# Cross-attention followed by a top-two mixture-of-experts feed-forward layer

A Trainium2 kernel in raw Bass, and a series of changes to it. Each change is traced through the code, then its result is given.

The kernel gives each engine its own instruction stream and orders the streams only with counted semaphores, which `reach` awaits at `i * per + k`. In the attention part the tensor engine makes keys, queries, scores and weighted sums in fixed PSUM banks. The scalar engine takes the high halves and the exponentials, the vector engine the low halves, row maxima and normalisation, and the gpsimd engine lays out keys and values. A prologue starts the pipeline, and `batch` then runs once for each of four batches with four head groups in each, the middle two in a device loop. Later parts route each token to two experts, run shared and routed feed-forward tiles, scatter the results to DRAM and add them back.

## The inputs

The reference program's inputs, by name, type and shape:

~~~text
x: float32 [4, 512, 128]
ctx_1024: float32 [4, 154, 128]
mask_SxS2_ik0: int32 [512, 154]
L0_xattn_Wq: float32 [128, 128]
L0_xattn_bq: float32 [128]
L0_xattn_Wk: float32 [128, 128]
L0_xattn_bk: float32 [128]
L0_xattn_Wv: float32 [128, 128]
L0_xattn_bv: float32 [128]
L0_xattn_Wo: float32 [128, 128]
L0_xattn_bo: float32 [128]
L0_ffn_Wg: float32 [128, 16]
L0_ffn_W1: float32 [16, 128, 256]
L0_ffn_b1: float32 [16, 256]
L0_ffn_W11: float32 [16, 128, 256]
L0_ffn_b11: float32 [16, 256]
L0_ffn_W2: float32 [16, 256, 128]
L0_ffn_b2: float32 [16, 128]
L0_ffn_Ws1: float32 [128, 512]
L0_ffn_bs1: float32 [512]
L0_ffn_Ws11: float32 [128, 512]
L0_ffn_bs11: float32 [512]
L0_ffn_Ws2: float32 [512, 128]
L0_ffn_bs2: float32 [128]
~~~

## The kernel

This version passes the check below. Parts that the changes do not touch are left out, as marked.

~~~python
from contextlib import ExitStack
import concourse.bass as bass
from concourse import mybir
ALU = mybir.AluOpType
ACT = mybir.ActivationFunctionType
AX = mybir.AxisListType
F32 = mybir.dt.float32
F32R = mybir.dt.float32r
BF16 = mybir.dt.bfloat16
I32 = mybir.dt.int32
U32 = mybir.dt.uint32
P = 128
B, S, D = 4, 512, 128
NH, DK = 16, 8
SK = 154
SKP = 160
NG, HG = 4, 4
NE, H = 16, 256
NX = 18
NT = B * S // P
QT = S // P
TOK = B * S
EPS = 1e-5
MASKED = -float(2 ** 100)
BIG = 1e30
TILES = 2 * TOK // P + NE
SLOTS = TILES * P
XW = D + 2
TB = 8
NB = 3 * NE
C_ID = 0
C_MQ = 128
C_MK = 129
C_SELM = 130
C_SELO = 134
C_EPS = 138
C_DESC = 139
C_UP = 155
C_T128 = 283
C_LT = 299
C_TILE = 555
C_SPARE = C_TILE + TILES
C_DEST = C_SPARE + TILES
C_QUAD = C_DEST + 2 * NT
C_PART = C_QUAD + HG
C_EXP = C_PART + 3
C_END = C_EXP + NE
V_BQ, V_BK, V_B1, V_B11, V_BS2 = 0, 4, 8, 44, 80
V_END = 81
NPRE = 14
CW = SKP + P
BW = 2 * H + D
WE = 2 * H + 2 * D
RP = 10
LAG = 4
class Chain:
    def __init__(self, eng, sem):
        self.eng, self.sem, self.base, self.i, self.per, self.k = eng, sem, 0, 0, 0, 0
    def then(self, ins):
        self.k += 1
        ins.then_inc(self.sem, 1)
        self.eng.wait_ge(self.sem, self.i * self.per + (self.base + self.k))
    def enter(self, i, per, first):
        self.base, self.i, self.per, self.k = self.base + self.k - first * per, i, per, 0
    def leave(self, end):
        assert self.k == self.per, (self.k, self.per)
        self.base, self.i, self.per, self.k = self.base + end * self.per, 0, 0, 0
def reach(eng, sem, i, per, k):
    if isinstance(i, int) and i * per + k <= 0:
        return
    eng.wait_ge(sem, i * per + k)
def first_of(i):
    return isinstance(i, int) and i == 0
def apart(eng, passed):
    eng.sem_inc(passed, 1)
def build(nc, x, ctx_t, wq, wk, wv, wo, mask_q, mask_k, mask_kl, bias_cols, bv_rows, bo_rows, wg, b_rows,
          w_ffn, consts, out):
    stack = ExitStack()
    with stack:
        def sb(name, shape, dt=F32):
            return stack.enter_context(nc.sbuf_tensor(name, shape, dt))
        def sem(name):
            return stack.enter_context(nc.semaphore(name))
        slot_dram = nc.dram_tensor("slot_rows", (SLOTS, XW), F32, kind="Internal").ap()
        result_dram = nc.dram_tensor("result_rows", (2 * TOK + SLOTS, D), F32, kind="Internal").ap()
# ... lines 86 to 96 left out
        def sa(name, shape, dt=F32):
            return attention.enter_context(nc.sbuf_tensor(name, shape, dt))
        sa("weights_before", [P, NPRE, 2, WE])
        wo_s, bvr, ctx_s = sa("wo_s", [P, D]), sa("bvr", [P, D]), sa("ctx_s", [P, B, CW])
        identb, repb = sa("identb", [P, P], BF16), sa("repb", [32, HG, 32], BF16)
        mq_b, mk_b, mkl_b = sa("mq_b", [P, QT, SK], BF16), sa("mk_b", [P, S], BF16), sa("mkl_b", [32, S], BF16)
        wq_hi, wq_lo = sa("wq_hi", [P, NG * P], F32R), sa("wq_lo", [P, NG * P], F32R)
        wk_hi, wk_lo = sa("wk_hi", [P, NG * P], F32R), sa("wk_lo", [P, NG * P], F32R)
        wv_hi, wv_lo = sa("wv_hi", [P, D], F32R), sa("wv_lo", [P, D], F32R)
        mbq, mbk = sa("mbq", [P, NG]), sa("mbk", [P, NG])
        mpad = sa("mpad", [P, 2, QT, P])
        vx, vl = sa("vx", [P, NH, 32]), sa("vl", [P, NG, HG, 32])
        setup = ExitStack()
        def ss(name, shape, dt=F32):
            return setup.enter_context(nc.sbuf_tensor(name, shape, dt))
        bor = ss("bor", [P, D])
        wq_raw, wk_raw, wv_raw = ss("wq_raw", [P, NG * P]), ss("wk_raw", [P, NG * P]), ss("wv_raw", [P, D])
        mq_raw, mk_raw, mkl_raw = ss("mq_raw", [P, QT, SK], I32), ss("mk_raw", [P, S], I32), ss("mkl_raw", [32, S], I32)
        key_on = ss("key_on", [P, QT, SK])
        row_any, row_inv, row_nan = ss("row_any", [P, QT]), ss("row_inv", [P, QT]), ss("row_nan", [P, QT])
        xn = ss("xn", [P, NT, D])
        setup.close()
        c_hi, c_lo = sa("c_hi", [P, CW], F32R), sa("c_lo", [P, CW], F32R)
        k_part, k_stack = sa("k_part", [P, NG, SKP], F32R), sa("k_stack", [P, NG, SKP])
        ks, ksl = sa("ks", [P, NH, SKP], F32R), sa("ksl", [P, NG, HG, 32], F32R)
        v_all = sa("v_all", [P, 2, D])
        q_part, qs = sa("q_part", [P, 2, S], F32R), sa("qs", [P, NG, S], F32R)
        pf = sa("pf", [P, RP, S])
        o_s = sa("o_s", [P, S])
        rinv = sa("rinv", [P, QT, HG])
        on, on_t = sa("on", [P, QT, D]), sa("on_t", [P, S])
        attention.close()
        w = sb("w", [P, NX, 2, WE], F32R)
# ... lines 130 to 142 left out
        def sh(name, shape, dt=F32):
            return shared.enter_context(nc.sbuf_tensor(name, shape, dt))
# ... lines 145 to 153 left out
        ps = stack.enter_context(nc.psum_tensor("ps", [P, 8, 512], F32))
        Q_, M_, KS_, ST_, O_, T_ = 0, 1, 2, 4, 6, 7
        CNT_, RANK_, AB_ = 2, 3, 4
        TX_, E_, TH_, Y_ = 0, 2, 4, 6
# ... lines 158 to 179 left out
        def _(sp):
# ... lines 181 to 215 left out
            for c in range(B):
                for k in range(2):
                    rows = result_dram[k * TOK + c * S:k * TOK + c * S + S, :].rearrange("(t p) d -> p t d", p=P)
                    sp.dma_start(xr[k][:, QT * c:QT * c + QT, 0:D], rows).then_inc(ld_r[c], 16)
            for c in range(B):
                sp.wait_ge(out_done, c + 1)
                sp.dma_start(out[:, QT * c:QT * c + QT, :], xs[:, QT * c:QT * c + QT, :]).then_inc(stored, 16)
            sp.wait_ge(zeroed, 16)
            sp.wait_ge(stored, 16 * B)
        @block.vector
        def _(dve):
# ... lines 227 to 242 left out
            def split_x(rnd):
                for c in range(4):
                    dve.wait_ge(xhi_done, 4 * (rnd - 1) + c + 1)
                    dve.tensor_tensor(x_lo[:, c * S:(c + 1) * S], ps[:, c, :],
                                      x_hi[:, c * S:(c + 1) * S].bitcast(F32), ALU.subtract).then_inc(xlo_done, 1)
            dve.memset(mpad[:, :, :, :], 0.0)
            dve.memset(vx[:, :, :], 0.0)
            dve.memset(vl[:, :, :, :], 0.0)
            dve.memset(one_b[:, :], 1.0)
            link(dve.memset(zero[:, :], 0.0))
            dve.memset(vx[:, :, DK:DK + 1], 1.0)
            for j in range(HG):
                last = dve.memset(vl[32 * j:32 * j + 32, :, j, DK:DK + 1], 1.0)
            last.then_inc(cleared, 1)
# ... lines 257 to 261 left out
            dve.tensor_copy(identb[:, :], ident)
            dve.tensor_copy(repb[:, :, :], cst[0:32, 0:32].unsqueeze(1).to_broadcast([32, HG, 32]))
            dve.tensor_scalar(mbq[:, :], vec[:, V_BQ:V_BQ + NG], cst[:, C_MQ:C_MQ + 1], None, ALU.mult)
            dve.tensor_scalar(mbk[:, :], vec[:, V_BK:V_BK + NG], cst[:, C_MK:C_MK + 1], None, ALU.mult)
# ... lines 266 to 274 left out
            link(dve.tensor_scalar(key_on[:, :, :], mq_raw[:, :, :], 0.0, None, ALU.not_equal))
            link(dve.tensor_reduce(row_any[:, :], key_on[:, :, :], AX.X, ALU.max))
            link(dve.reciprocal(row_inv[:, :], row_any[:, :]))
            link(dve.tensor_tensor(row_nan[:, :], row_any[:, :], row_inv[:, :], ALU.mult))
            link(dve.tensor_scalar(row_nan[:, :], row_nan[:, :], -1.0, None, ALU.add))
            for q in range(QT):
                rows = xs[:, :, :].rearrange("p (b q) d -> p b q d", q=QT)[:, :, q, :]
                last = dve.scalar_tensor_tensor(out=rows, in0=rows, scalar=row_nan[:, q:q + 1],
                                                in1=bor[:, :].unsqueeze(1).to_broadcast([P, B, D]),
                                                op0=ALU.add, op1=ALU.add)
            last.then_inc(consts_done, 1)
            split_x(1)
            def key_stack(b, m):
                reach(dve, k_part_done, b, 4, m + 1)
                reach(dve, ks_done, b, 16, 4 * m + 4 - 16)
                dve.scalar_tensor_tensor(out=k_stack[:, m % 4, :], in0=ps[:, Q_, 0:SKP],
                                         scalar=vec[:, V_BK + m % 4:V_BK + m % 4 + 1], in1=k_part[:, m % 4, :].bitcast(F32),
                                         op0=ALU.add, op1=ALU.subtract).then_inc(k_stack_done, 1)
            def q_stack(b, m):
                reach(dve, q_part_done, b, 4, m + 1)
                reach(dve, st_mm, b, 20, 5 * m + 5 - 20)
                dve.scalar_tensor_tensor(out=qs[:, m % 4, :], in0=ps[:, Q_, :],
                                         scalar=vec[:, V_BQ + m % 4:V_BQ + m % 4 + 1], in1=q_part[:, m % 2, :].bitcast(F32),
                                         op0=ALU.add, op1=ALU.subtract).then_inc(qs_done, 1)
            def row_max(b, m, q):
                for a in range(2):
                    reach(dve, smax_mm, b, 32, 8 * m + 2 * q + a + 1)
                    dve.tensor_reduce(mpad[:, m % 2, q, 96 + 2 * a:98 + 2 * a],
                                      ps[:, KS_ + a, 0:2 * SK].rearrange("p (c k) -> p c k", c=2),
                                      AX.X, ALU.max, negate=True).then_inc(max_done, 1)
            def normalize(b, m):
                reach(dve, ot_mm, b, 4, m + 1)
                if m % 4 == 0:
                    reach(dve, ont_mm, b, 1, m // 4)
                o = ps[:, T_, :].rearrange("p (q j c) -> p q j c", q=QT, j=HG)
                dve.reciprocal(rinv[:, :, :], o[:, :, :, DK]).then_inc(rinv_done, 1)
                reach(dve, rinv_done, b, 4, m + 1)
                dve.tensor_tensor(on[:, :, 32 * (m % 4):32 * (m % 4) + 32].rearrange("p q (j d) -> p q j d", d=DK),
                                  o[:, :, :, 0:DK], rinv[:, :, :].unsqueeze(3).to_broadcast([P, QT, HG, DK]),
                                  ALU.mult).then_inc(on_done, 1)
            def context_low(b, nb):
                reach(dve, ctx_hi_done, b, 1, nb + 1)
                dve.tensor_tensor(c_lo[:, :], ctx_s[:, bass.ds(b + nb, 1), :].rearrange("p a n -> p (a n)"),
                                  c_hi[:, :].bitcast(F32), ALU.subtract).then_inc(ctx_split, 1)
            def value_rows(b, nb):
                reach(dve, v_mm, b, 1, nb + 1)
                reach(dve, vx_done, b, 4, 4 * nb)
                reach(dve, vl_done, b, 4, 4 * nb)
                dve.tensor_tensor(v_all[:, :, :], ps[:, M_, 0:2 * D].rearrange("p (a n) -> p a n", a=2),
                                  bvr[:, :].unsqueeze(1).to_broadcast([P, 2, D]), ALU.add).then_inc(v_done, 1)
            def add_attention(b, nb):
                reach(dve, x1_mm, b, 1, nb + 1)
                tiles = bass.ds((b + nb) * QT, QT)
                dve.tensor_tensor(xs[:, tiles, :], ps[:, T_, :].rearrange("p (q d) -> p q d", q=QT), xs[:, tiles, :],
                                  ALU.add).then_inc(x1_done, 1)
            def batch(b, last=False):
                for g in range(NG):
                    next1, next2 = not last or g + 1 < NG, not last or g + 2 < NG
                    if next1:
                        row_max(b, g + 1, 1)
                    if g == 3 and not last:
                        value_rows(b, 1)
                    if next2:
                        key_stack(b, g + 2)
                    if next1:
                        row_max(b, g + 1, 2)
                        row_max(b, g + 1, 3)
                    if g == 1 and not first_of(b):
                        add_attention(b, -1)
                    if g == 1 and not last:
                        context_low(b, 1)
                    if next2:
                        q_stack(b, g + 2)
                    if g or not first_of(b):
                        normalize(b, g - 1)
                    if next2:
                        row_max(b, g + 2, 0)
            context_low(0, 0)
            key_stack(0, 0)
            q_stack(0, 0)
            row_max(0, 0, 0)
            key_stack(0, 1)
            row_max(0, 0, 1)
            row_max(0, 0, 2)
            q_stack(0, 1)
            row_max(0, 0, 3)
            value_rows(0, 0)
            row_max(0, 1, 0)
            batch(0)
            with dve.Fori(1, B - 1) as b:
                batch(b)
            batch(B - 1, last=True)
            normalize(B - 1, NG - 1)
            add_attention(B - 1, 0)
            dve.wait_ge(x1_done, B)
            norm(xs, xr[0], 2)
            split_x(2)
            dve.wait_ge(lg_mm, 1)
            link(dve.tensor_copy(lg[:, :, :], ps[:, CNT_, 0:NT * NE].rearrange("p (t e) -> p t e", e=NE)))
            def row(v):
                return v[:, :].unsqueeze(2).to_broadcast([P, NT, NE])
            desc = cst[:, C_DESC:C_DESC + NE].unsqueeze(1).to_broadcast([P, NT, NE])
            def first_max(of, m, one):
                link(dve.tensor_reduce(m[:, :], of[:, :, :], AX.X, ALU.max))
                link(dve.tensor_tensor(one[:, :, :], of[:, :, :], row(m), ALU.is_equal))
                link(dve.tensor_tensor(one[:, :, :], one[:, :, :], desc, ALU.mult))
                link(dve.tensor_reduce(mi[:, :], one[:, :, :], AX.X, ALU.max))
                link(dve.tensor_tensor(one[:, :, :], row(mi), desc, ALU.is_equal))
            first_max(lg, m1, one1)
            link(dve.scalar_tensor_tensor(out=top[:, :, :], in0=one1[:, :, :], scalar=-BIG, in1=lg[:, :, :],
                                          op0=ALU.mult, op1=ALU.add))
            first_max(top, m2, one2)
# ... lines 387 to 394 left out
            link(dve.tensor_reduce(count[:, :], ps[:, CNT_, 0:NT * NE].rearrange("p (t e) -> p e t", e=NE),
                                   AX.X, ALU.add))
            full = [P, NE, NE]
            link(dve.tensor_tensor(scr[:, 0:NE, :], count[:, :].unsqueeze(2).to_broadcast(full),
                                   cst[:, C_T128:C_T128 + NE].unsqueeze(1).to_broadcast(full), ALU.is_gt))
            link(dve.tensor_reduce(tiles[:, :], scr[:, 0:NE, :], AX.X, ALU.add))
            link(dve.tensor_tensor(scr[:, 0:NE, :], tiles[:, :].unsqueeze(1).to_broadcast(full),
                                   cst[:, C_LT:C_LT + NE * NE].rearrange("p (a c) -> p a c", c=NE), ALU.mult))
            link(dve.tensor_reduce(first_tile[:, :], scr[:, 0:NE, :], AX.X, ALU.add))
            link(dve.scalar_tensor_tensor(out=top[:, :, :], in0=first_tile[:, :].unsqueeze(1).to_broadcast([P, NT, NE]),
                                          scalar=float(P),
                                          in1=ps[:, RANK_, 0:NT * NE].rearrange("p (t e) -> p t e", e=NE),
                                          op0=ALU.mult, op1=ALU.add))
            for k, one in enumerate((one1, one2)):
                link(dve.tensor_tensor(scr2[:, :, :], one[:, :, :], top[:, :, :], ALU.mult))
                link(dve.tensor_reduce(slot_f[:, k, :], scr2[:, :, :], AX.X, ALU.add))
            dve.wait_ge(copied, 1)
            for k in range(2):
# ... lines 413 to 417 left out
            link(dve.tensor_tensor(scr[0:1, :, :], cst[0:1, C_TILE:C_TILE + TILES].unsqueeze(2).to_broadcast(grid),
                                   end_tile[0:1, :].unsqueeze(1).to_broadcast(grid), ALU.is_ge))
            link(dve.tensor_reduce(te_f[:, :], scr[0:1, :, :], AX.X, ALU.add))
            dve.tensor_scalar(te[:, :], te_f[:, :], float(NE - 1), float(NX - NE), ALU.min, ALU.add)
            for of, row_ in ((first_tile, first_row), (end_tile, end_row)):
                link(dve.tensor_tensor(scr2[0:NB, 0, :], of[0:NB, :], cst[0:NB, C_EXP:C_EXP + NE], ALU.mult))
                link(dve.tensor_reduce(row_[:, :], scr2[0:NB, 0, :], AX.X, ALU.add))
            tile_row = cst[0:NB, C_TILE:C_TILE + TILES]
            link(dve.tensor_scalar(from_row[:, :], tile_row, first_row[:, 0:1], None, ALU.is_ge))
            dve.scalar_tensor_tensor(out=tile_one[:, :], in0=tile_row, scalar=end_row[:, 0:1], in1=from_row[:, :],
                                     op0=ALU.is_lt, op1=ALU.mult).then_inc(tile_known, 1)
            def linear_half(k):
                u = k % 4
                dve.wait_ge(b_mm, k + 1)
                dve.wait_ge(silu_done, k + 1)
                reach(dve, hlo_done, 0, 0, k - 3)
                dve.scalar_tensor_tensor(out=f_h[:, k % 4, :], in0=ps[:, AB_ + 2 * (k % 2) + 1, :],
                                         scalar=vec[:, V_B11 + u:V_B11 + u + 1], in1=f_s[:, k % 2, :],
                                         op0=ALU.add, op1=ALU.mult).then_inc(h_done, 1)
            def h_low(k):
                dve.wait_ge(hhi_done, k + 1)
                reach(dve, w2_mm, 0, 0, k - 3)
                dve.tensor_tensor(h_lo[:, k % 4, :], f_h[:, k % 4, :], h_hi[:, k % 4, :].bitcast(F32),
                                  ALU.subtract).then_inc(hlo_done, 1)
            def add_shared(c):
                dve.wait_ge(ytt_mm, c + 1)
                rows = xs[:, QT * c:QT * c + QT, :]
                dve.tensor_tensor(rows, ps[:, c % 2, :].rearrange("p (q d) -> p q d", q=QT), rows,
                                  ALU.add).then_inc(x2_done, 1)
# ... lines 447 to 453 left out
            def meta(i, g):
                reach(dve, ld_g[g], i, 16, 16)
                dve.tensor_copy(gate[:, 4 * g:4 * g + 4].unsqueeze(2), xg[:, g, :, D:D + 1])
                dve.tensor_tensor(dest[:, 4 * g:4 * g + 4].unsqueeze(2), xg[:, g, :, D + 1:D + 2],
                                  cst[:, bass.ds(i * TB + (C_SPARE + 4 * g), 4)].unsqueeze(2),
                                  ALU.add).then_inc(meta_done, 1)
            def x_low(i, g):
                reach(dve, xghi_done, i, 2, g + 1)
                reach(dve, e_mm, i, TB, 4 * g - 4)
                dve.tensor_tensor(xg_lo[:, g % 2, :], ps[:, TX_ + g % 2, :], xg_hi[:, g % 2, :].bitcast(F32),
                                  ALU.subtract).then_inc(xglo_done, 1)
            def hidden(i, k):
                reach(dve, esilu_done, i, TB, k + 1)
                reach(dve, th_mm, i, TB, k - 1)
                dve.tensor_tensor(e_h[:, k % 2, :], ps[:, E_ + k % 2, H:2 * H], e_s[:, k % 2, :],
                                  ALU.mult).then_inc(eh_done, 1)
            def hidden_low(i, k):
                reach(dve, ehi_done, i, TB, k + 1)
                reach(dve, ey_mm, i, TB, k - 1)
                dve.tensor_tensor(e_lo[:, k % 2, :], ps[:, TH_ + k % 2, 0:H], e_hi[:, k % 2, :].bitcast(F32),
                                  ALU.subtract).then_inc(elo_done, 1)
            def result(i, k):
                reach(dve, ey_mm, i, TB, k + 1)
                reach(dve, returned[k % 4], i, 32, 16 * (k // 4))
                reach(dve, meta_done, i, 2, k // 4 + 1)
                dve.tensor_scalar(yo[:, k % 4, :], ps[:, Y_ + k % 2, 0:D], gate[:, k % TB:k % TB + 1], None,
                                  ALU.mult).then_inc(yo_done, 1)
            def tiles_of(i, last=False):
                for k in range(TB):
                    hidden(i, k)
# ... lines 484 to 502 left out
            for c in range(B):
                dve.wait_ge(ld_r[c], 32)
                rows = xs[:, QT * c:QT * c + QT, :]
                link(dve.tensor_tensor(rows, rows, xr[0][:, QT * c:QT * c + QT, 0:D], ALU.add))
                dve.tensor_tensor(rows, rows, xr[1][:, QT * c:QT * c + QT, 0:D], ALU.add).then_inc(out_done, 1)
        @block.gpsimd
        def _(pool):
            def key_stacks(b, m):
# ... lines 511 to 519 left out
                pool.tensor_copy(ksl[:, m % 4, :, :],
                                 ks[:, HG * (m % 4):HG * (m % 4) + HG, P:SKP].bitcast(F32)).then_inc(ksl_done, 1)
            def values(b, m):
                reach(pool, v_done, b, 1, m // 4 + 1)
                reach(pool, pv_mm, b, 20, 5 * m + 5 - 20)
                apart(pool, pool_passed)
                cols = slice(32 * (m % 4), 32 * (m % 4) + 32)
                pool.tensor_copy(vx[:, HG * (m % 4):HG * (m % 4) + HG, 0:DK],
                                 v_all[:, 0, cols].rearrange("p (h d) -> p h d", d=DK)).then_inc(vx_done, 1)
                pool.tensor_tensor(vl[:, m % 4, :, 0:DK],
                                   v_all[:, 1, cols].rearrange("p (j d) -> p j d", d=DK),
                                   cst[:, C_QUAD:C_QUAD + HG].unsqueeze(2).to_broadcast([P, HG, DK]),
                                   ALU.mult).then_inc(vl_done, 1)
            def split_weights(b, k):
# ... lines 534 to 539 left out
                pool.tensor_tensor(lo, w_raw[:, k % 2, :], hi.bitcast(F32), ALU.subtract).then_inc(w_split, 1)
            def batch(b, last=False):
                for g in range(NG):
                    if not last or g + 2 < NG:
                        key_stacks(b, g + 2)
                    if not last or g + 1 < NG:
                        values(b, g + 1)
                    if not last:
                        split_weights(b, g + 2)
# ... lines 549 to 581 left out
            def send(i):
                for k in range(TB):
                    reach(pool, yo_done, i, TB, k + 1)
                    apart(pool, pool_passed)
                    pool.indirect_dma_start(out=result_dram[:, :],
                                            out_offset=bass.IndirectOffsetOnAxis(ap=dest[:, k:k + 1], axis=0),
                                            in_=yo[:, k % 4, :], in_offset=None).then_inc(returned[k % 4], 16)
# ... lines 589 to 592 left out
        def _(act):
            def std_dev(rnd):
                act.wait_ge(ln_var, rnd)
                act.activation(std[:, :], mv[:, :, 1], ACT.Sqrt, bias=cst[:, C_EPS:C_EPS + 1]).then_inc(ln_std, 1)
            def x_high(rnd):
                for c in range(4):
                    act.wait_ge(xt_done, 4 * (rnd - 1) + c + 1)
                    act.activation(x_hi[:, c * S:(c + 1) * S], ps[:, c, :], ACT.Copy).then_inc(xhi_done, 1)
# ... lines 601 to 605 left out
            def k_hi(b, m):
                reach(act, k_mm, b, 4, m + 1)
                reach(act, k_stack_done, b, 4, m + 1 - 4)
                act.activation(k_part[:, m % 4, :], ps[:, Q_, 0:SKP], ACT.Identity, bias=mbk[:, m % 4:m % 4 + 1],
                               scale=cst[:, C_MK:C_MK + 1]).then_inc(k_part_done, 1)
            def q_hi(b, m):
                reach(act, q_mm, b, 4, m + 1)
                reach(act, qs_done, b, 4, m - 1)
                act.activation(q_part[:, m % 2, :], ps[:, Q_, :], ACT.Identity, bias=mbq[:, m % 4:m % 4 + 1],
                               scale=cst[:, C_MQ:C_MQ + 1]).then_inc(q_part_done, 1)
            def q_max_rows(b, m):
                reach(act, mt_mm, b, 4, m + 1)
                act.activation(qs[96:128, m % 4, :], ps[96:128, M_, :], ACT.Copy).then_inc(qmax_done, 1)
            def exponent(b, g, t):
                n = 5 * g + t
                reach(act, st_mm, b, 20, n + 1)
                reach(act, pv_mm, b, 20, n + 1 - RP)
                act.activation(pf[:, n % RP, :], ps[:, ST_ + n % 2, :], ACT.Exp, scale=DK ** -0.5).then_inc(exp_done, 1)
            def context_high(b, nb):
                reach(act, k_mm, b, 4, 4 * nb)
                reach(act, v_mm, b, 1, nb)
                apart(act, act_passed)
                act.activation(c_hi[:, :], ctx_s[:, bass.ds(b + nb, 1), :].rearrange("p a n -> p (a n)"),
                               ACT.Copy).then_inc(ctx_hi_done, 1)
            def outputs(b, g):
                reach(act, pv_mm, b, 20, 5 * g + 5)
                reach(act, ot_mm, b, 4, g)
                act.activation(o_s[:, :], ps[:, O_, :], ACT.Copy).then_inc(os_done, 1)
            def turned_outputs(b, nb):
                reach(act, ont_mm, b, 1, nb + 1)
                reach(act, x1_mm, b, 1, nb)
                act.activation(on_t[:, :], ps[:, T_, :], ACT.Copy).then_inc(ont_done, 1)
            def batch(b, last=False):
                for g in range(NG):
                    next1, next2 = not last or g + 1 < NG, not last or g + 2 < NG
                    exponent(b, g, 0)
                    if next2:
                        k_hi(b, g + 2)
                    exponent(b, g, 1)
                    if g == 1 and not first_of(b):
                        turned_outputs(b, -1)
                    exponent(b, g, 2)
                    if g or not first_of(b):
                        outputs(b, g - 1)
                    if g == 1 and not last:
                        context_high(b, 1)
                    exponent(b, g, 3)
                    if next2:
                        q_hi(b, g + 2)
                    if next1:
                        q_max_rows(b, g + 1)
                    exponent(b, g, 4)
# ... lines 658 to 673 left out
            def silu(k):
                u = k % 4
                act.wait_ge(a_mm, k + 1)
                reach(act, h_done, 0, 0, k - 1)
                act.activation(f_s[:, k % 2, :], ps[:, AB_ + 2 * (k % 2), :], ACT.Silu,
                               bias=vec[:, V_B1 + u:V_B1 + u + 1]).then_inc(silu_done, 1)
            def h_high(k):
                act.wait_ge(h_done, k + 1)
                reach(act, w2_mm, 0, 0, k - 3)
                act.activation(h_hi[:, k % 4, :], f_h[:, k % 4, :], ACT.Copy).then_inc(hhi_done, 1)
            def sums(c):
                act.wait_ge(w2_mm, 4 * c + 4)
                reach(act, ytt_mm, 0, 0, c)
                act.activation(yt[:, :], ps[:, c % 2, :], ACT.Identity, bias=vec[:, V_BS2:V_BS2 + 1]).then_inc(yt_done, 1)
# ... lines 688 to 695 left out
            def x_group(i, g):
                reach(act, tx_mm, i, 2, g + 1)
                reach(act, e_mm, i, TB, 4 * g - 4)
                act.activation(xg_hi[:, g % 2, :], ps[:, TX_ + g % 2, :], ACT.Copy).then_inc(xghi_done, 1)
            def silu_tile(i, k):
                reach(act, e_mm, i, TB, k + 1)
                reach(act, eh_done, i, TB, k - 1)
                act.activation(e_s[:, k % 2, :], ps[:, E_ + k % 2, 0:H], ACT.Silu).then_inc(esilu_done, 1)
            def hidden_high(i, k):
                reach(act, th_mm, i, TB, k + 1)
                reach(act, ey_mm, i, TB, k - 1)
                act.activation(e_hi[:, k % 2, :], ps[:, TH_ + k % 2, 0:H], ACT.Copy).then_inc(ehi_done, 1)
            def tiles_of(i, last=False):
                for k in range(TB):
                    silu_tile(i, k)
# ... lines 711 to 720 left out
            i = TILES // TB - 1
            tiles_of(i, last=True)
            hidden_high(i, TB - 1)
        @block.tensor
        def _(pe):
            def split_mm(out_ap, w_hi_ap, w_lo_ap, m_hi_ap, m_lo_ap, start=True, stop=True):
                pe.matmul(out_ap, w_hi_ap, m_hi_ap, start=start, stop=False)
                pe.matmul(out_ap, w_hi_ap, m_lo_ap, start=False, stop=False)
                return pe.matmul(out_ap, w_lo_ap, m_hi_ap, start=False, stop=stop)
            def turn_tokens(of, rnd):
                for t in range(NT):
                    pe.wait_ge(xn_done, NT * (rnd - 1) + t + 1)
                    last = pe.transpose(ps[:, t // 4, (t % 4) * P:(t % 4 + 1) * P], of[:, t, 0:D], ident)
                    if t % 4 == 3:
                        last.then_inc(xt_done, 1)
            pe.wait_ge(ld_c, 32)
            turn_tokens(xn, 1)
            pe.wait_ge(xlo_done, 4)
            def keys(b, m):
                reach(pe, ctx_split, b, 1, m // 4 + 1)
                reach(pe, qs_done, b, 4, m)
                w = slice(P * (m % 4), P * (m % 4) + P)
                split_mm(ps[:, Q_, 0:SKP], wk_hi[:, w], wk_lo[:, w], c_hi[:, 0:SKP], c_lo[:, 0:SKP]).then_inc(k_mm, 1)
            def queries(b, m):
                reach(pe, k_stack_done, b, 4, m + 1)
                tok = bass.ds(b * S + m // 4 * S, S)
                w = slice(P * (m % 4), P * (m % 4) + P)
                split_mm(ps[:, Q_, :], wq_hi[:, w], wq_lo[:, w], x_hi[:, tok], x_lo[:, tok]).then_inc(q_mm, 1)
            def values(b, nb):
                reach(pe, qmax_done, b, 4, 4 * nb)
                for a, w in enumerate((slice(0, P), slice(SKP, SKP + P))):
                    last = split_mm(ps[:, M_, D * a:D * a + D], c_hi[:, w], c_lo[:, w], wv_hi[:, :], wv_lo[:, :])
                last.then_inc(v_mm, 1)
            def score_rows(b, m, q):
                reach(pe, qs_done, b, 4, m + 1)
                reach(pe, ks_done, b, 16, 4 * m + 4)
                for a in range(2):
                    reach(pe, max_done, b, 32, 8 * m + 2 * q + a - 1)
                    o = ps[:, KS_ + a, 0:2 * SK].rearrange("p (c k) -> p c k", c=2)
                    h = HG * (m % 4) + 2 * a
                    pe.matmul(o, identb[:, :], mq_b[:, q:q + 1, :].to_broadcast([P, 2, SK]), start=True, stop=False)
                    pe.matmul(o, qs[0:96, m % 4, P * q:P * q + P], ks[0:96, h:h + 2, 0:SK],
                              start=False, stop=True).then_inc(smax_mm, 1)
            def turn_max(b, m):
                reach(pe, max_done, b, 32, 8 * m + 8)
                reach(pe, qmax_done, b, 4, m)
                reach(pe, v_done, b, 1, m // 4 + 1)
                for q in range(QT):
                    last = pe.transpose(ps[:, M_, P * q:P * q + P], mpad[:, m % 2, q, :], ident)
                last.then_inc(mt_mm, 1)
            def scores(b, m, t):
                n, g = 5 * m + t, m % 4
                if t == 0:
                    reach(pe, qmax_done, b, 4, m + 1)
                    reach(pe, ksl_done, b, 4, m + 1)
                reach(pe, exp_done, b, 20, n - 1)
                o = ps[:, ST_ + n % 2, :]
                if t == 0:
                    pe.matmul(o, repb[:, :, :], mkl_b[:, :], start=True, stop=False)
                    lhs = ksl[:, g, :, :]
                else:
                    pe.matmul(o, identb[:, :], mk_b[:, :], start=True, stop=False)
                    lhs = ks[:, HG * g + t - 1, 0:P]
                pe.matmul(o, lhs, qs[:, g, :], start=False, stop=True).then_inc(st_mm, 1)
            def weighted(b, m, t):
                n, g = 5 * m + t, m % 4
                if t == 0:
                    reach(pe, os_done, b, 4, m)
                    reach(pe, vx_done, b, 4, m + 1)
                    reach(pe, vl_done, b, 4, m + 1)
                    reach(pe, exp_done, b, 20, n + 5)
                    last = pe.matmul(ps[:, O_, :], vl[:, g, :, :], pf[:, n % RP, :], start=True, stop=False,
                                     skip_group_check=True)
                else:
                    j = t - 1
                    last = pe.matmul(ps[32 * j:32 * j + 32, O_, :], vx[:, HG * g + j, :], pf[:, n % RP, :],
                                     start=False, stop=True, skip_group_check=True)
                last.then_inc(pv_mm, 1)
            def turn_out(b, m):
                reach(pe, os_done, b, 4, m + 1)
                reach(pe, on_done, b, 4, m)
                if m % 4 == 0:
                    reach(pe, x1_done, b, 1, m // 4)
                for q in range(QT):
                    last = pe.transpose(ps[:, T_, P * q:P * q + P], o_s[:, P * q:P * q + P], ident)
                last.then_inc(ot_mm, 1)
            def turn_batch(b, nb):
                reach(pe, on_done, b, 4, 4 * nb + 4)
                for q in range(QT):
                    last = pe.transpose(ps[:, T_, P * q:P * q + P], on[:, q, :], ident)
                last.then_inc(ont_mm, 1)
            def project(b, nb):
                reach(pe, ont_done, b, 1, nb + 1)
                for q in range(QT):
                    last = pe.matmul(ps[:, T_, P * q:P * q + P], on_t[:, P * q:P * q + P], wo_s[:, :],
                                     start=True, stop=True)
                last.then_inc(x1_mm, 1)
            def batch(b, last=False):
                for g in range(NG):
                    next1, next2 = not last or g + 1 < NG, not last or g + 2 < NG
                    started = g or not first_of(b)
                    scores(b, g, 2)
                    if next2:
                        keys(b, g + 2)
                    if next1:
                        score_rows(b, g + 1, 1)
                    if g == 3 and not last:
                        values(b, 1)
                    if g == 1 and not first_of(b):
                        turn_batch(b, -1)
                    scores(b, g, 3)
                    if started:
                        for t in range(5):
                            weighted(b, g - 1, t)
                    if next1:
                        score_rows(b, g + 1, 2)
                    if g == 1 and not first_of(b):
                        project(b, -1)
                    scores(b, g, 4)
                    if next1:
                        score_rows(b, g + 1, 3)
                    if next2:
                        queries(b, g + 2)
                    if started:
                        turn_out(b, g - 1)
                    if next1:
                        turn_max(b, g + 1)
                        scores(b, g + 1, 0)
                        scores(b, g + 1, 1)
                    if next2:
                        score_rows(b, g + 2, 0)
            pe.wait_ge(consts_done, 1)
            keys(0, 0)
            queries(0, 0)
            score_rows(0, 0, 0)
            keys(0, 1)
            score_rows(0, 0, 1)
            queries(0, 1)
            score_rows(0, 0, 2)
            values(0, 0)
            score_rows(0, 0, 3)
            turn_max(0, 0)
            scores(0, 0, 0)
            scores(0, 0, 1)
            score_rows(0, 1, 0)
            batch(0)
            with pe.Fori(1, B - 1) as b:
                batch(b)
            batch(B - 1, last=True)
            for t in range(5):
                weighted(B - 1, NG - 1, t)
            turn_out(B - 1, NG - 1)
            turn_batch(B - 1, 0)
            project(B - 1, 0)
            turn_tokens(xr[0], 2)
            pe.wait_ge(xlo_done, 8)
            for t in range(NT):
                cols = slice(P * t, P * t + P)
                last = split_mm(ps[:, CNT_, NE * t:NE * t + NE], x_hi[:, cols], x_lo[:, cols], wg_hi[:, :], wg_lo[:, :])
            last.then_inc(lg_mm, 1)
            def first(k):
                reach(pe, silu_done, 0, 0, k - 1)
                reach(pe, h_done, 0, 0, k - 1)
                e, u, tok = k % 4 // 2, k % 2, slice(k // 4 * S, k // 4 * S + S)
                for m, done in ((0, a_mm), (1, b_mm)):
                    cols = slice(H * m + P * u, H * m + P * u + P)
                    split_mm(ps[:, AB_ + 2 * (k % 2) + m, :], w[:, e, 0, cols], w[:, e, 1, cols], x_hi[:, tok],
                             x_lo[:, tok]).then_inc(done, 1)
            def second(k):
# ... lines 890 to 897 left out
            def turn_sums(c):
                pe.wait_ge(yt_done, c + 1)
                for q in range(QT):
                    last = pe.transpose(ps[:, c % 2, P * q:P * q + P], yt[:, P * q:P * q + P], ident)
                last.then_inc(ytt_mm, 1)
            def rank_rows():
                pe.wait_ge(sel_done, 1)
                picks = sel[:, :, :].rearrange("p t e -> p (t e)")
                pe.matmul(ps[:, CNT_, 0:NT * NE], one_b[:, :], picks, start=True, stop=True)
                pe.matmul(ps[:, RANK_, 0:NT * NE], up_b[:, :], picks, start=True, stop=True, skip_group_check=True)
                for t in range(NT - 1):
                    n = NT - 1 - t
                    last = pe.matmul(ps[:, RANK_, NE * (t + 1):NT * NE].rearrange("p (a e) -> p a e", e=NE), one_b[:, :],
                                     sel[:, t:t + 1, :].to_broadcast([P, n, NE]), start=False, stop=True,
                                     skip_group_check=True)
                last.then_inc(rank_mm, 1)
            first(0)
# ... lines 915 to 923 left out
            def expert_of(n):
                return pe.value_load(te[0:1, n:n + 1], min_val=NX - NE, max_val=NX - 1)
            def tile_biases(n, out_ap, cols):
                pe.matmul(out_ap, tile_one[:, n:n + 1].to_broadcast([NB, P]), b_all[:, cols], start=True, stop=False)
            def weights(e, part, cols):
                return w[:, bass.ds(e, 1), part, cols].rearrange("p a n -> p (a n)")
            def turn_rows(g):
                pe.wait_ge(ld_g[g % 2], 16 + 16 * (g // 2))
                reach(pe, xglo_done, 0, 0, g - 1)
                for j in range(4):
                    last = pe.transpose(ps[:, TX_ + g % 2, P * j:P * j + P], xg[:, g % 2, j, 0:D], ident)
                last.then_inc(tx_mm, 1)
            def up(n, e):
# ... lines 937 to 942 left out
                split_mm(o, hi, lo, weights(e, 0, slice(0, 2 * H)), weights(e, 1, slice(0, 2 * H)),
                         start=False).then_inc(e_mm, 1)
            def turn_hidden(n):
                pe.wait_ge(eh_done, n + 1)
                reach(pe, elo_done, 0, 0, n - 1)
                for c in range(2):
                    last = pe.transpose(ps[:, TH_ + n % 2, P * c:P * c + P], e_h[:, n % 2, P * c:P * c + P], ident)
                last.then_inc(th_mm, 1)
# ... lines 951 to 1003 left out
def kernel(x, ctx_1024, mask_SxS2_ik0, L0_xattn_Wq, L0_xattn_bq, L0_xattn_Wk, L0_xattn_bk, L0_xattn_Wv, L0_xattn_bv,
# ... lines 1005 to 1009 left out
    def stacked(w):
        return np.tile(np.asarray(w).T.reshape(D, NG, 1, 32), (1, 1, 4, 1)).reshape(D, NG * P)
    def stacked_bias(v):
        return np.tile(np.asarray(v).reshape(NG, 1, 32), (1, 4, 1)).reshape(NG, P).T
    def halves(w):
        return np.stack([w[..., 0:H], w[..., H:2 * H]])
# ... lines 1016 to 1029 left out
    arrays = {
# ... lines 1031 to 1041 left out
        "bv_rows": np.tile(np.asarray(L0_xattn_bv), (P, 1)),
        "bo_rows": np.tile(np.asarray(L0_xattn_bo), (P, 1)),
        "wg": L0_ffn_Wg,
        "b_rows": np.tile(np.concatenate([L0_ffn_b1, L0_ffn_b11, L0_ffn_b2], axis=1), (3, 1)),
# ... lines 1046 to 1050 left out
    aps = [nc.dram_tensor(name, a.shape, mybir.dt.from_np(a.dtype), kind="ExternalInput").ap()
           for name, a in arrays.items()]
    out = nc.dram_tensor("out", (P, NT, D), F32, kind="ExternalOutput").ap()
# ... lines 1054 to 1057 left out
~~~

## The check

Each version is built for the chip and then run in the instruction-level simulator with its race detector on. The run must end, and the outputs must be finite and agree with the reference within bounds. A version can fail by a data race (a PSUM bank conflict among them), a semaphore race, a deadlock, NaN or inf, wrong values, a read of memory that it has not written, or a refusal by the build. The simulator fills memory that was never written with NaN and refuses most reads of bytes that still belong to an earlier tile.

## Change 1, to the kernel above

~~~diff
--- before.py
+++ after.py
@@ -297,11 +297,10 @@
                                          scalar=vec[:, V_BQ + m % 4:V_BQ + m % 4 + 1], in1=q_part[:, m % 2, :].bitcast(F32),
                                          op0=ALU.add, op1=ALU.subtract).then_inc(qs_done, 1)
             def row_max(b, m, q):
-                for a in range(2):
-                    reach(dve, smax_mm, b, 32, 8 * m + 2 * q + a + 1)
-                    dve.tensor_reduce(mpad[:, m % 2, q, 96 + 2 * a:98 + 2 * a],
-                                      ps[:, KS_ + a, 0:2 * SK].rearrange("p (c k) -> p c k", c=2),
-                                      AX.X, ALU.max, negate=True).then_inc(max_done, 1)
+                reach(dve, smax_mm, b, 16, 4 * m + q + 1)
+                dve.tensor_reduce(mpad[:, m % 2, q, 96:96 + HG].rearrange("p (a c) -> p a c", a=2),
+                                  ps[:, KS_:KS_ + 2, 0:2 * SK].rearrange("p a (c k) -> p a c k", c=2),
+                                  AX.X, ALU.max, negate=True).then_inc(max_done, 1)
             def normalize(b, m):
                 reach(dve, ot_mm, b, 4, m + 1)
                 if m % 4 == 0:
@@ -350,15 +349,12 @@
                     if next2:
                         row_max(b, g + 2, 0)
             context_low(0, 0)
-            key_stack(0, 0)
-            q_stack(0, 0)
-            row_max(0, 0, 0)
-            key_stack(0, 1)
-            row_max(0, 0, 1)
-            row_max(0, 0, 2)
-            q_stack(0, 1)
-            row_max(0, 0, 3)
+            for m in range(2):
+                key_stack(0, m)
+                q_stack(0, m)
             value_rows(0, 0)
+            for q in range(QT):
+                row_max(0, 0, q)
             row_max(0, 1, 0)
             batch(0)
             with dve.Fori(1, B - 1) as b:
@@ -754,15 +750,16 @@
             def score_rows(b, m, q):
                 reach(pe, qs_done, b, 4, m + 1)
                 reach(pe, ks_done, b, 16, 4 * m + 4)
+                reach(pe, max_done, b, 16, 4 * m + q)
                 for a in range(2):
-                    reach(pe, max_done, b, 32, 8 * m + 2 * q + a - 1)
                     o = ps[:, KS_ + a, 0:2 * SK].rearrange("p (c k) -> p c k", c=2)
                     h = HG * (m % 4) + 2 * a
                     pe.matmul(o, identb[:, :], mq_b[:, q:q + 1, :].to_broadcast([P, 2, SK]), start=True, stop=False)
-                    pe.matmul(o, qs[0:96, m % 4, P * q:P * q + P], ks[0:96, h:h + 2, 0:SK],
-                              start=False, stop=True).then_inc(smax_mm, 1)
+                    last = pe.matmul(o, qs[0:96, m % 4, P * q:P * q + P], ks[0:96, h:h + 2, 0:SK],
+                                     start=False, stop=True)
+                last.then_inc(smax_mm, 1)
             def turn_max(b, m):
-                reach(pe, max_done, b, 32, 8 * m + 8)
+                reach(pe, max_done, b, 16, 4 * m + 4)
                 reach(pe, qmax_done, b, 4, m)
                 reach(pe, v_done, b, 1, m // 4 + 1)
                 for q in range(QT):
@@ -850,19 +847,16 @@
                     if next2:
                         score_rows(b, g + 2, 0)
             pe.wait_ge(consts_done, 1)
-            keys(0, 0)
-            queries(0, 0)
-            score_rows(0, 0, 0)
-            keys(0, 1)
-            score_rows(0, 0, 1)
-            queries(0, 1)
-            score_rows(0, 0, 2)
+            for m in range(2):
+                keys(0, m)
+                queries(0, m)
             values(0, 0)
-            score_rows(0, 0, 3)
+            for q in range(QT):
+                score_rows(0, 0, q)
             turn_max(0, 0)
+            score_rows(0, 1, 0)
             scores(0, 0, 0)
             scores(0, 0, 1)
-            score_rows(0, 1, 0)
             batch(0)
             with pe.Fori(1, B - 1) as b:
                 batch(b)
~~~

The change has `row_max` reduce both score banks in one instruction per `q`, signals `smax_mm` and `max_done` once per `q` instead of twice, and reorders the vector and tensor prologues. Two things are to be checked: whether the reordered prologues leave every semaphore wait of either engine satisfiable, and whether `score_rows` writes banks `KS_` and `KS_ + 1` only after `row_max` has read both.

In the vector prologue `context_low(0, 0)` comes first, then `key_stack` and `q_stack` for m of 0 and 1, `value_rows(0, 0)` and five `row_max` calls. On the tensor queue `keys(0, 0)` needs `ctx_split` 1, `queries(0, 0)` needs `k_stack_done` 1, `keys(0, 1)` needs `qs_done` 1 and `queries(0, 1)` needs `k_stack_done` 2. Both stacks thus precede any `row_max`, just as all four projections precede any `score_rows`. `values(0, 0)` and `value_rows(0, 0)` sit between on both queues. After that `score_rows(0, 0, q)` needs `max_done` q and `row_max(0, 0, q)` needs `smax_mm` q + 1, so they alternate. `turn_max(0, 0)` needs 4, as does `score_rows(0, 1, 0)`, which now precedes `scores(0, 0, 0)` and whose `qs_done` 2 comes from `q_stack(0, 1)`; a batch's 4 × 4 rows match the factor 16.

One `tensor_reduce` reads `ps[:, KS_:KS_ + 2, 0:2 * SK]`, so one `max_done` count covers both banks. `reach(pe, max_done, b, 16, 4 * m + q)` stands ahead of either bank's matmuls and counts every earlier row. In return, `last.then_inc(smax_mm, 1)` belongs to the final matmul of `KS_ + 1`. The Trainium skill's TensorE page says matmuls complete in program order, so `KS_` is finished too.

Verdict: it passes the check.

Result: the version passed the check.

## Change 2, on top of change 1

~~~diff
--- before.py
+++ after.py
@@ -750,8 +750,8 @@
             def score_rows(b, m, q):
                 reach(pe, qs_done, b, 4, m + 1)
                 reach(pe, ks_done, b, 16, 4 * m + 4)
-                reach(pe, max_done, b, 16, 4 * m + q)
                 for a in range(2):
+                    reach(pe, max_done, b, 32, 8 * m + 2 * q + a - 1)
                     o = ps[:, KS_ + a, 0:2 * SK].rearrange("p (c k) -> p c k", c=2)
                     h = HG * (m % 4) + 2 * a
                     pe.matmul(o, identb[:, :], mq_b[:, q:q + 1, :].to_broadcast([P, 2, SK]), start=True, stop=False)
~~~

The change replaces the single `max_done` wait at the head of `score_rows` with one wait inside the loop over `a`, at 32 counts per batch and eight per `m`. Two things are to be checked: whether every count that `score_rows` awaits is one `max_done` reaches before `row_max` needs the next `smax_mm`, and whether each matmul into `KS_ + a` follows the `row_max` read of that bank.

`row_max` signals `max_done` once per `q`, and `score_rows` signals `smax_mm` once, on the last matmul of its loop over `a`. The new wait counts two per `q`. For `score_rows(0, 0, 0)` its values are -1 and 0, which `reach` skips, so both banks are written and `smax_mm` becomes 1. `row_max(0, 0, 0)` then raises `max_done` to 1. In `score_rows(0, 0, 1)` the pass `a` = 0 awaits 1 and goes on, while the pass `a` = 1 awaits 2.

The second `max_done` count comes from `row_max(0, 0, 1)`, which awaits `smax_mm` 2. That count belongs to the matmul behind the wait for `a` = 1. The tensor engine stands on `max_done` at 1 and the vector engine on `smax_mm` at 1, and neither can move.

For the banks, a row must follow 4m + q reductions, and 8m + 2q + a - 1 is at least that everywhere except the very first pass, which follows none. No matmul overwrites an unread bank; the waits ask too much, and the kernel deadlocks.

Verdict: it deadlocks.

Result: the version deadlocked.

~~~text
DeadlockException: Deadlock detected!
simulate(): machine quiescent with 28 timeline(s) still parked — deadlock:
  core 0 I-1213: parked on SemWait { wait: SyncWait { sync_type: semaphore, id: 124, ant_name: Some("k_stack_done"), wait_mode: sem_ge_imm, wait_value: Some(3), wait_reg: None }, receive_overhead_ns: 8 }
  core 0 I-1792: parked on SemWait { wait: SyncWait { sync_type: semaphore, id: 137, ant_name: Some("mt_mm"), wait_mode: sem_ge_imm, wait_value: Some(1), wait_reg: None }, receive_overhead_ns: 8 }
  core 0 I-1794: parked on DeviceAcquire { device: Engine { engine: Activation, component: WAIT_STAGE }, role: OTHER, parts: DeviceParts { mask: 65535, mode: 0 } }
  core 0 I-1796: parked on DeviceAcquire { device: Engine { engine: Activation, component: WAIT_STAGE }, role: OTHER, parts: DeviceParts { mask: 65535, mode: 0 } }
[cut]
~~~

## Change 3, on top of change 1

~~~diff
--- before.py
+++ after.py
@@ -349,12 +349,15 @@
                     if next2:
                         row_max(b, g + 2, 0)
             context_low(0, 0)
-            for m in range(2):
-                key_stack(0, m)
-                q_stack(0, m)
+            key_stack(0, 0)
+            q_stack(0, 0)
+            row_max(0, 0, 0)
+            key_stack(0, 1)
+            row_max(0, 0, 1)
+            row_max(0, 0, 2)
+            q_stack(0, 1)
+            row_max(0, 0, 3)
             value_rows(0, 0)
-            for q in range(QT):
-                row_max(0, 0, q)
             row_max(0, 1, 0)
             batch(0)
             with dve.Fori(1, B - 1) as b:
~~~

The change reorders the vector prologue so that the `row_max(0, 0, q)` calls are interleaved with the `key_stack` and `q_stack` calls, leaving the tensor prologue as it is. Two things are to be checked: whether `value_rows(0, 0)` signals `v_done` in time for `turn_max(0, 0)`, and whether the `smax_mm` wait of `row_max(0, 0, 0)` can be met before `key_stack(0, 1)` has signalled `k_stack_done`.

`turn_max(0, 0)` awaits `max_done` 4 and `v_done` 1. On the vector queue the four `row_max(0, 0, q)` calls now precede `value_rows(0, 0)`, which awaits `v_mm` 1 from `values(0, 0)`. On the tensor queue that call precedes all `score_rows`, and `score_rows` does not await `v_done`. The value path therefore closes no circle of its own.

`row_max(0, 0, 0)` awaits `smax_mm` 1, which only `score_rows(0, 0, 0)` signals. The tensor prologue places that call after `queries(0, 1)`, whose first line `reach(pe, k_stack_done, b, 4, m + 1)` awaits 2. `key_stack(0, 0)` has given 1; the second count comes from `key_stack(0, 1)`, which now stands behind `row_max(0, 0, 0)`.

The Trainium skill's PSUM page calls the vector queue strict FIFO, and its TensorE page has matmuls start in program order. So `key_stack(0, 1)` cannot pass the waiting reduction, nor the score matmuls the waiting query projection. `keys(0, 1)` still runs, since `q_stack(0, 0)` gave `qs_done` 1; then `k_stack_done` stays at 1, `smax_mm` at 0, and both engines stop.

Verdict: it deadlocks.

Result: the version deadlocked.

~~~text
DeadlockException: Deadlock detected!
simulate(): machine quiescent with 43 timeline(s) still parked — deadlock:
  core 0 I-1200: parked on SemWait { wait: SyncWait { sync_type: semaphore, id: 124, ant_name: Some("k_stack_done"), wait_mode: sem_ge_imm, wait_value: Some(2), wait_reg: None }, receive_overhead_ns: 8 }
  core 0 I-1790: parked on SemWait { wait: SyncWait { sync_type: semaphore, id: 132, ant_name: Some("q_mm"), wait_mode: sem_ge_imm, wait_value: Some(2), wait_reg: None }, receive_overhead_ns: 8 }
  core 0 I-1792: parked on DeviceAcquire { device: Engine { engine: Activation, component: WAIT_STAGE }, role: OTHER, parts: DeviceParts { mask: 65535, mode: 0 } }
  core 0 I-1794: parked on DeviceAcquire { device: Engine { engine: Activation, component: WAIT_STAGE }, role: OTHER, parts: DeviceParts { mask: 65535, mode: 0 } }
[cut]
~~~
